# A change to a kernel

A Trainium2 kernel in raw Bass. Each change is traced through the code before it is run; then its result is given, and at the end why.

## The inputs

From the reference program:

~~~python
kernel_name = 'mk_hybrid_d2_jaxref_r8_92e97d'
~~~

The reference program's inputs, by name, type and shape:

~~~text
L0_attn_a_x_bld: float32 [2, 1024, 128]
L0_attn_a_Wq: float32 [128, 16, 64]
L0_attn_a_Wkv_down: float32 [128, 32]
L0_attn_a_Wk_up: float32 [32, 16, 64]
L0_attn_a_Wv_up: float32 [32, 16, 64]
L0_attn_a_Wout: float32 [16, 64, 128]
L0_attn_b_norm_w: float32 [128]
L0_attn_b_skip_w: float32 [256, 128]
L0_attn_b_in_w: float32 [256, 128]
L0_attn_b_conv_w: float32 [256, 4]
L0_attn_b_conv_b: float32 [256]
L0_attn_b_wd1: float32 [64, 256]
L0_attn_b_wd2: float32 [256, 64]
L0_attn_b_wd2_b: float32 [256]
L0_attn_b_wb: float32 [16, 256]
L0_attn_b_wc: float32 [16, 256]
L0_attn_b_A_log: float32 [256, 16]
L0_attn_b_W_D: float32 [256]
L0_attn_b_out_w: float32 [128, 256]
L0_ffn_W_fc: float32 [512, 128]
L0_ffn_W_proj: float32 [128, 512]
L1_attn_a_gamma: float32 [1, 1, 128]
L1_attn_a_beta: float32 [1, 1, 128]
L1_attn_a_w_qkv: float32 [128, 384]
L1_attn_a_w_out: float32 [128, 128]
L1_attn_a_b_out: float32 [128]
L1_attn_b_w_qkv: float32 [128, 384]
L1_attn_b_b_qkv: float32 [384]
L1_attn_b_w_proj: float32 [128, 128]
L1_attn_b_b_proj: float32 [128]
L1_ffn_Wg: float32 [8, 128, 512]
L1_ffn_Wu: float32 [8, 128, 512]
L1_ffn_Wd: float32 [8, 512, 128]
~~~

## The kernel

This version passes the check below. Parts that the changes do not touch are left out, as marked.

~~~python
from contextlib import ExitStack
import numpy as np
import concourse.bass as bass
from concourse import mybir
ALU = mybir.AluOpType
ACT = mybir.ActivationFunctionType
AX = mybir.AxisListType.X
F32 = mybir.dt.float32
F32R = mybir.dt.float32r
BF16 = mybir.dt.bfloat16
P = 128
B, L, D = 2, 1024, 128
T = B * L
NB = T // P
LB = L // P
EPS = 1e-5
MASKED = -3.0e38
AF_WORDS, AR_WORDS = 21 * 1024, 15616
def wait(eng, sem, n):
    if n > 0:
        eng.wait_ge(sem, n)
class Chain:
    def __init__(self, eng, sem):
        self.eng, self.sem, self.n = eng, sem, 0
# ... lines 25 to 28 left out
def mm3(pe, out, lhs, rhs, start=True, stop=True):
    (ah, al), (bh, bl) = lhs, rhs
    pe.matmul(out, ah, bh, start=start, stop=False)
    pe.matmul(out, ah, bl, start=False, stop=False)
    return pe.matmul(out, al, bh, start=False, stop=stop)
def f32(ap):
    return ap.bitcast(F32)
def build(nc, a, out, upto=8):
    ctx = ExitStack()
    with ctx:
        def sb(name, shape, dt=F32):
            return ctx.enter_context(nc.sbuf_tensor(name, shape, dt))
        def sem(name):
            return ctx.enter_context(nc.semaphore(name))
        ps = ctx.enter_context(nc.psum_tensor("ps", [P, 8, 512], F32))
        def bank(i, n=1):
            return ps[:, i:i + n, :].rearrange("p b c -> p (b c)")
        ident = sb("ident", [P, P])
        ident_bf = sb("ident_bf", [P, P], BF16)
        causal_bf = sb("causal_bf", [P, P], BF16)
        half_pow = sb("half_pow", [P, NB])
        ones_row = sb("ones_row", [1, P])
        X = sb("X", [P, NB, D])
        R = sb("R", [P, NB, D])
        XN = sb("XN", [P, NB, D])
# ... lines 54 to 62 left out
        AR = sb("AR", [P, AR_WORDS], F32R)
        def carver(arena, total):
            at = [0]
            def take(*shape):
                n = 1
                for s in shape:
                    n *= s
                lo = at[0]
                at[0] += n
                assert at[0] <= total, (at[0], total)
                v = arena[:, lo:lo + n]
                if len(shape) == 2:
                    v = v.rearrange("p (a b) -> p a b", a=shape[0])
                if len(shape) == 3:
                    v = v.rearrange("p (a b c) -> p a b c", a=shape[0], b=shape[1])
                return v
            return take
        chain_dve = sem("chain_dve")
        chain_act = sem("chain_act")
# ... lines 82 to 90 left out
        x_done = sem("x_done")
# ... lines 92 to 97 left out
        def ln_dve(dve, link, s, per_batch=None):
# ... lines 99 to 165 left out
        def xt(lo, n):
            return XH[:, lo:lo + n], XL[:, lo:lo + n]
        H0, HD, LD = 16, 64, 32
        G0 = H0 // 4
        tf, tr = carver(AF, AF_WORDS), carver(AR, AR_WORDS)
# ... lines 171 to 220 left out
        CH = [(u, c, min(4, qb + 1 - 4 * c)) for u, (hh, qb) in enumerate(STEPS) for c in range((qb + 4) // 4)]
        FIRST_CH = [next(i for i, x in enumerate(CH) if x[0] == u) for u in range(len(STEPS))] + [len(CH)]
        NU, NC = len(STEPS), len(CH)
# ... lines 224 to 238 left out
        def s0_pe(pe):
# ... lines 240 to 259 left out
            for b in range(B):
# ... lines 261 to 271 left out
                for g in range(G0):
# ... lines 273 to 281 left out
                    def scores(u):
                        hh, qb = STEPS[u]
                        if u >= 2:
                            pe.wait_ge(s0_e, NU * gg + u - 1)
                        for c in range((qb + 4) // 4):
                            n = min(4, qb + 1 - 4 * c) * P
                            o = bank(2 * (u % 2) + c)
                            pe.matmul(o[:, 0:n], qst[:, hh, P * qb:P * qb + P], kst[:, 512 * c:512 * c + n],
                                      start=True, stop=True)
                        pe.matmul(o[:, n - P:n], ident_bf[:, :], causal_bf[:, :], start=False, stop=True,
                                  skip_group_check=True).then_inc(s0_s, 1)
                    def turn(u):
                        pe.wait_ge(s0_e, NU * gg + u + 1)
                        for i in range(FIRST_CH[u], FIRST_CH[u + 1]):
                            _, c, n = CH[i]
# ... lines 297 to 302 left out
                    def pv(u):
                        hh, qb = STEPS[u]
                        for i in range(FIRST_CH[u], FIRST_CH[u + 1]):
                            _, c, n = CH[i]
                            k = NC * gg + i
                            copied(pe, k + 1)
                            for j in range(n):
                                kb = 4 * c + j
                                ins = pe.matmul(bank(6 + qb // 4)[LD * hh:LD * hh + LD, P * (qb % 4):P * (qb % 4) + P],
                                                lat_tok[:, kb, :], pt[:, k % 4, P * j:P * j + P],
                                                start=kb == 0, stop=kb == qb)
                            ins.then_inc(s0_pv, 1)
# ... lines 315 to 333 left out
        def s0_act(act, link):
# ... lines 335 to 339 left out
            for r in range(2):
                act.activation(a32.rearrange("p (j r) c -> p j r c", r=2)[:, :, r, :],
                               bank(5 + 2 * r)[:, 0:256].rearrange("p (j c) -> p j c", j=8), ACT.Copy,
                               scale=HD ** -0.5).then_inc(chain_act, 1)
# ... lines 344 to 355 left out
            for b in range(B):
# ... lines 357 to 362 left out
                for g in range(G0):
# ... lines 364 to 376 left out
                    for u, (hh, qb) in enumerate(STEPS):
# ... lines 378 to 383 left out
                        act.activation(pm[:, u % 2, 0:n], bank(2 * (u % 2), 2)[:, 0:n], ACT.Exp,
                                       bias=negm[:, u % 4:u % 4 + 1],
# ... lines 386 to 394 left out
        def s0_dve(dve, link):
# ... lines 396 to 403 left out
            for b in range(B):
# ... lines 405 to 410 left out
                for g in range(G0):
# ... lines 412 to 429 left out
                    for u, (hh, qb) in enumerate(STEPS):
# ... lines 431 to 434 left out
                        dve.tensor_reduce(negm[:, u % 4:u % 4 + 1], bank(2 * (u % 2), 2)[:, 0:n], AX, ALU.max,
                                          negate=True).then_inc(s0_m, 1)
# ... lines 437 to 448 left out
        tf, tr = carver(AF, AF_WORDS), carver(AR, AR_WORDS)
# ... lines 450 to 457 left out
        def spike_thresholds(steps=5, beta=0.9, threshold=1.0):
# ... lines 459 to 467 left out
            for k in range(1, steps + 1):
                lo, hi = f(0), f(4)
                while np.nextafter(lo, hi) < hi:
                    mid = f((lo + hi) / f(2))
                    lo, hi = (lo, mid) if spikes(mid) >= k else (mid, hi)
# ... lines 473 to 508 left out
        def down(pe, k, i):
            n = 4 * k + i
            pe.wait_ge(s1_h, 16 * k + 4 * i + 4)
            wait(pe, s1_yc, n - 1)
# ... lines 513 to 517 left out
        def s1_act(act, link, s):
# ... lines 519 to 523 left out
            for n in range(16 * k, 16 * k + 16):
                act.wait_ge(s1_z, n + 1)
                wait(act, s1_h, n - 1)
                act.activation(ffr[:, n % 2, :], bank(2 + n % 2), ACT.Relu).then_inc(s1_r, 1)
        def s1_dve(dve, link, s):
            k = s // 2
            dve.wait_ge(s1_fhi, k + 1)
            dve.tensor_tensor(fcT[1], bank(2), f32(fcT[0]), ALU.subtract).then_inc(s1_flo, 1)
            ln_dve(dve, link, s)
            def spikes(i):
# ... lines 534 to 539 left out
                for thr in THR[1:]:
                    link(dve.scalar_tensor_tensor(out=c, in0=y, scalar=thr, in1=c, op0=ALU.is_gt, op1=ALU.add))
                xs = X[:, 4 * i:4 * i + 4, :].rearrange("p t d -> p (t d)")
                dve.scalar_tensor_tensor(out=xs, in0=c, scalar=1.0 / len(THR), in1=xs, op0=ALU.mult,
                                         op1=ALU.add).then_inc(x_done, 1)
            for i in range(4):
                for c in range(FF):
# ... lines 547 to 550 left out
                    dve.scalar_tensor_tensor(out=ffh[:, i % 2, c, :], in0=bank(2 + n % 2), scalar=0.0,
                                             in1=ffr[:, n % 2, :], op0=ALU.max, op1=ALU.mult).then_inc(s1_h, 1)
                if i:
                    spikes(i - 1)
            spikes(3)
            dve.wait_ge(x_done, X_AFTER[s + 1])
        NE, FE = 8, 4
# ... lines 558 to 570 stand in the diff
        m_wl = sem("m_wl")
        m_gu = sem("m_gu")
        m_sg = sem("m_sg")
        m_h = sem("m_h")
        m_hh = sem("m_hh")
        m_hl = sem("m_hl")
        m_d = sem("m_d")
# ... lines 578 to 580 left out
        NT = 4
        PER = NE * NT * FE
        def moe_load(q, s):
            k = (s - 5) // 2
            q.wait_ge(x_done, X_AFTER[s])
            for e in range(NE):
                n = NE * k + e
                wait(q, m_wl, n - 1)
# ... lines 589 to 592 left out
                q.dma_start(w[:, 1024:WCOL].rearrange("p (c d) -> p c d", c=FE),
                            a["L1_ffn_Wd"][e].rearrange("(c p) d -> p c d", p=P)).then_inc(r, 16)
        def moe_weights(n):
            return mwh[n % 2], mwl[n % 2]
        def moe_pe(pe, s):
            k = (s - 5) // 2
            ln_pe(pe, s)
            def up(n):
                e, i, c = n // (NT * FE), n // FE % NT, n % FE
                m = PER * k + n
# ... lines 603 to 613 stand in the diff
                m = PER * k + n
                pe.wait_ge(m_hl, m + 1)
                wh, wl = moe_weights(NE * k + e)
# ... lines 617 to 634 stand in the diff
        def moe_act(act, link, s):
            k = (s - 5) // 2
            def split(n):
                act.wait_ge((m_w, m_w2)[n % 2], 48 * (n // 2 + 1))
                wait(act, m_d, NT * FE * (n - 1))
                act.activation(mwh[n % 2], mraw[:, n % 2, :], ACT.Copy).then_inc(m_wh, 1)
            split(NE * k)
            ln_act(act, link, s)
# ... lines 643 to 650 stand in the diff
                    split(NE * k + n // (NT * FE) + 1)
# ... lines 652 to 659 stand in the diff
                dve.wait_ge(m_wh, n + 1)
                dve.tensor_tensor(mwl[n % 2], mraw[:, n % 2, :], f32(mwh[n % 2]), ALU.subtract).then_inc(m_wl, 1)
# ... lines 662 to 673 stand in the diff
                    dve.tensor_tensor(macc[:, i, :], macc[:, i, :], o, ALU.add).then_inc(m_acc, 1)
            split(NE * k)
            ln_dve(dve, link, s)
# ... lines 677 to 684 stand in the diff
                    total(n // FE - 1)
                if n % (NT * FE) == 3 and n // (NT * FE) + 1 < NE:
                    split(NE * k + n // (NT * FE) + 1)
            finish(PER - 1)
            total(NE * NT - 1)
# ... lines 690 to 696 stand in the diff
        EG = P // NS
        NG = P // EG
        tf, tr = carver(AF, AF_WORDS), carver(AR, AR_WORDS)
        sw_raw = tf(EC, D)
        iw_raw = tf(EC, D)
        cw = tf(EC, KW)
        cb = tf(EC)
# ... lines 704 to 734 left out
        hc = ctx.enter_context(nc.sbuf_tensor("hc", [P, 2, L], F32))
# ... lines 736 to 803 left out
        def s2_pe(pe, s):
# ... lines 805 to 822 left out
            for b in range(B):
                wait(pe, x_done, X_AFTER[s] + b)
                for n in range(8):
                    kind, c, i = n // 4, n // 2 % 2, n % 2
# ... lines 827 to 874 left out
                k0 = b * EC * NG
# ... lines 876 to 890 left out
        def s2_act(act, link, s):
# ... lines 892 to 905 left out
            for b in range(B):
                wait(act, x_done, X_AFTER[s] + b)
                for n in range(8):
                    kind, c, i = n // 4, n // 2 % 2, n % 2
# ... lines 910 to 927 left out
                for n in range(4):
                    c, i = n // 2, n % 2
                    act.wait_ge(s2_z, 4 * b + n + 1)
                    act.activation(sp_e[:, c, 512 * i:512 * i + 512], bank(n), ACT.Abs,
                                   bias=db[:, c:c + 1]).then_inc(s2_ab, 1)
# ... lines 933 to 944 left out
                for k in range(EC * NG):
                    kk = b * EC * NG + k
                    G = k // NG * NG + ORDER[k % NG]
                    for i in range(2):
# ... lines 949 to 951 left out
                        act.activation(dA[:, kk % 2, 512 * i:512 * i + 512], bank(v % 3), ACT.Exp,
                                       scale=negA[:, G:G + 1]).then_inc(s2_dA, 1)
# ... lines 954 to 1018 left out
        tf, tr = carver(AF, AF_WORDS), carver(AR, AR_WORDS)
# ... lines 1020 to 1109 left out
        def s4_dve(dve, link, s):
            dve.wait_ge(s4_wh, 2)
            dve.tensor_tensor(w4l, w4_raw, f32(w4h), ALU.subtract).then_inc(s4_wl, 1)
            ln_dve(dve, link, s)
            for b in range(B):
                dve.wait_ge(s4_k, b + 1)
                dve.tensor_reduce(k4m[:, b:b + 1], bank(4, 2), AX, ALU.max, negate=True).then_inc(s4_m, 1)
# ... lines 1117 to 1122 left out
                dve.tensor_tensor(ctxm, bank(2)[:, 0:P], head_mask, ALU.mult).then_inc(s4_cm, 1)
                dve.wait_ge(s4_c, 3 * b + 2)
                dve.tensor_scalar(m2, bank(3)[:, 0:P], k4r[:, b:b + 1], HD4 ** -0.5, ALU.mult,
                                  ALU.mult).then_inc(s4_cm, 1)
                dve.wait_ge(s4_cm, 4 * b + 3)
                dve.tensor_tensor(g4l, bank(2)[:, 0:P], f32(g4h), ALU.subtract).then_inc(s4_cm, 1)
                dve.wait_ge(s4_y, b + 1)
                xb = X[:, LB * b:LB * b + LB, :].rearrange("p t d -> p (t d)")
                rb_ = R[:, LB * b:LB * b + LB, :].rearrange("p t d -> p (t d)")
                link(dve.tensor_tensor(xb, xb, bank(6, 2), ALU.add))
                dve.tensor_tensor(xb, xb, rb_, ALU.add).then_inc(x_done, 1)
                dve.wait_ge(x_done, X_AFTER[s] + b + 1)
# ... lines 1135 to 1315 stand in the diff
                bsrc = b6_raw[0:1, D * kind:D * kind + D].rearrange("p (x i d) -> p x i d", x=SS, i=HS)
                for x in range(SS):
                    w = SS * kind + x
                    act.activation(rep_h[:, w, :].rearrange("p (i c d) -> p i c d", i=HS, c=4),
                                   src[:, x].unsqueeze(2).to_broadcast([P, HS, 4, HD6]),
                                   ACT.Copy).then_inc(chain_act, 1)
                    act.activation(b6rep[0:1, w, :].rearrange("p (i c d) -> p i c d", i=HS, c=4),
                                   bsrc[:, x].unsqueeze(2).to_broadcast([1, HS, 4, HD6]),
                                   ACT.Copy).then_inc(chain_act, 1)
# ... lines 1325 to 1377 stand in the diff
                src = w6_raw[:, D * kind:D * kind + D].rearrange("p (x i d) -> p x i d", x=SS, i=HS)
                for x in range(SS):
                    w = SS * kind + x
                    ins = dve.tensor_tensor(rep_l[:, w, :].rearrange("p (i c d) -> p i c d", i=HS, c=4),
                                            src[:, x].unsqueeze(2).to_broadcast([P, HS, 4, HD6]),
                                            f32(rep_h[:, w, :]).rearrange("p (i c d) -> p i c d", i=HS, c=4),
                                            ALU.subtract)
                    if w < 2 * SS - 1:
                        ins.then_inc(chain_dve, 1)
                        link.n += 1
            ins.then_inc(s6_wl, 1)
# ... lines 1389 to 1456 stand in the diff
        DVE = {0: s0_dve, 1: s1_dve, 2: s2_dve, 3: s1_dve, 4: s4_dve, 5: moe_dve, 6: s6_dve, 7: moe_dve}
        POOL = {2: s2_pool, 4: s4_pool, 6: s6_pool}
        LOAD = {1: s1_load, 2: s2_load, 3: s1_load, 4: s4_load, 5: moe_load, 6: s6_load, 7: moe_load}
        X_AFTER = {1: 2, 2: 6, 3: 8, 4: 12, 5: 14, 6: 18, 7: 34, 8: 38}
        block = ctx.enter_context(nc.Block())
        @block.sync
        def _(sp):
            sp.dma_start(X[:, :, :], x_dram).then_inc(x_loaded, 16)
# ... lines 1465 to 1467 left out
            sp.wait_ge(x_done, X_AFTER[upto])
            sp.dma_start(out_dram, X[:, :, :]).then_inc(out_sem, 16)
            sp.wait_ge(out_sem, 16)
        @block.gpsimd
        def _(pool):
# ... lines 1473 to 1481 left out
            pool.memset(ones_row[:, :], 1.0).then_inc(consts_ready, 1)
# ... lines 1483 to 1487 left out
        def _(pe):
# ... lines 1489 to 1491 left out
        def _(act):
# ... lines 1493 to 1496 left out
        def _(dve):
# ... lines 1498 to 1521 left out
~~~

## The check

Each version is built for the chip and then run in the instruction-level simulator with its race detector on. The run must end, and the outputs must be finite and agree with the reference within bounds. A version can fail by a data race, a semaphore race, a deadlock, NaN or inf, wrong values, a read of memory that it has not written, or a refusal by the build. The simulator fills memory that was never written with NaN and refuses most reads of bytes that still belong to an earlier tile.

## Change 1, to the kernel above

~~~diff
--- before.py
+++ after.py
@@ -558,13 +558,13 @@
         tf, tr = carver(AF, AF_WORDS), carver(AR, AR_WORDS)
         WCOL = 3 * FE * P
         mraw = tf(2, WCOL)
-        msg = tf(2, 512)
-        mh = tf(2, 512)
+        msg = tf(3, 512)
+        mh = tf(3, 512)
         macc = tf(4, 512)
         mwh = [tr(WCOL), tr(WCOL)]
         mwl = [tr(WCOL), tr(WCOL)]
-        mhh = tr(2, 512)
-        mhl = tr(2, 512)
+        mhh = tr(3, 512)
+        mhl = tr(3, 512)
         m_w = sem("m_w")
         m_w2 = sem("m_w2")
         m_wh = sem("m_wh")
@@ -603,11 +603,11 @@
                 if n % (NT * FE) == 0:
                     pe.wait_ge(m_wl, NE * k + e + 1)
                 pe.wait_ge(ln_lo, 4 * s + i + 1)
-                wait(pe, m_h, m - 1)
+                wait(pe, m_h, m - 2)
                 wh, wl = moe_weights(NE * k + e)
                 for g in range(2):
                     o = 512 * g + P * c
-                    ins = mm3(pe, bank(2 * g + m % 2), (wh[:, o:o + P], wl[:, o:o + P]), xt(512 * i, 512))
+                    ins = mm3(pe, bank(3 * g + m % 3), (wh[:, o:o + P], wl[:, o:o + P]), xt(512 * i, 512))
                 ins.then_inc(m_gu, 1)
             def down_e(n):
                 e, i, c = n // (NT * FE), n // FE % NT, n % FE
@@ -617,18 +617,19 @@
                 o = 1024 + P * c
                 if c == 0:
                     wait(pe, m_acc, m // FE - 1)
-                mm3(pe, bank(4 + m // FE % 2), (wh[:, o:o + P], wl[:, o:o + P]),
-                    (mhh[:, m % 2, :], mhl[:, m % 2, :]), start=c == 0, stop=c == FE - 1).then_inc(m_d, 1)
+                mm3(pe, bank(6 + m // FE % 2), (wh[:, o:o + P], wl[:, o:o + P]),
+                    (mhh[:, m % 3, :], mhl[:, m % 3, :]), start=c == 0, stop=c == FE - 1).then_inc(m_d, 1)
             pe.wait_ge(ln_lo, 4 * s + 4)
             up(0)
+            up(1)
             for n in range(PER):
-                if n + 1 < PER:
-                    up(n + 1)
+                if n + 2 < PER:
+                    up(n + 2)
                 down_e(n)
             for i in range(NT):
                 pe.wait_ge(m_acc, NE * NT * (k + 1) - NT + i + 1)
                 for t in range(4):
-                    ins = pe.transpose(bank(6 + i % 2)[:, P * t:P * t + P], macc[:, i, P * t:P * t + P], ident[:, :])
+                    ins = pe.transpose(bank(i % 2)[:, P * t:P * t + P], macc[:, i, P * t:P * t + P], ident[:, :])
                 ins.then_inc(m_tr, 1)
                 if i == 1:
                     pe.wait_ge(x_done, X_AFTER[s] + 2)
@@ -643,8 +644,8 @@
             for n in range(PER):
                 m = PER * k + n
                 act.wait_ge(m_gu, m + 1)
-                wait(act, m_h, m - 1)
-                act.activation(msg[:, m % 2, :], bank(m % 2), ACT.Silu).then_inc(m_sg, 1)
+                wait(act, m_h, m - 2)
+                act.activation(msg[:, m % 3, :], bank(m % 3), ACT.Silu).then_inc(m_sg, 1)
                 if n:
                     hi(act, m - 1)
                 if n % (NT * FE) == 2 and n // (NT * FE) + 1 < NE:
@@ -652,8 +653,8 @@
             hi(act, PER * k + PER - 1)
         def hi(act, m):
             act.wait_ge(m_h, m + 1)
-            wait(act, m_d, m - 1)
-            act.activation(mhh[:, m % 2, :], mh[:, m % 2, :], ACT.Copy).then_inc(m_hh, 1)
+            wait(act, m_d, m - 2)
+            act.activation(mhh[:, m % 3, :], mh[:, m % 3, :], ACT.Copy).then_inc(m_hh, 1)
         def moe_dve(dve, link, s):
             k = (s - 5) // 2
             def split(n):
@@ -662,12 +663,12 @@
             def finish(n):
                 m = PER * k + n
                 dve.wait_ge(m_hh, m + 1)
-                dve.tensor_tensor(mhl[:, m % 2, :], mh[:, m % 2, :], f32(mhh[:, m % 2, :]),
+                dve.tensor_tensor(mhl[:, m % 3, :], mh[:, m % 3, :], f32(mhh[:, m % 3, :]),
                                   ALU.subtract).then_inc(m_hl, 1)
             def total(q):
                 e, i = q // NT, q % NT
                 dve.wait_ge(m_d, FE * (NE * NT * k + q + 1))
-                o = bank(4 + q % 2)
+                o = bank(6 + q % 2)
                 if e == 0:
                     dve.tensor_copy(macc[:, i, :], o).then_inc(m_acc, 1)
                 else:
@@ -677,8 +678,8 @@
             for n in range(PER):
                 m = PER * k + n
                 dve.wait_ge(m_sg, m + 1)
-                wait(dve, m_hl, m - 1)
-                dve.tensor_tensor(mh[:, m % 2, :], bank(2 + m % 2), msg[:, m % 2, :], ALU.mult).then_inc(m_h, 1)
+                wait(dve, m_hl, m - 2)
+                dve.tensor_tensor(mh[:, m % 3, :], bank(3 + m % 3), msg[:, m % 3, :], ALU.mult).then_inc(m_h, 1)
                 if n:
                     finish(n - 1)
                 if n % FE == 2 and n > FE:
@@ -690,7 +691,7 @@
             for i in range(NT):
                 dve.wait_ge(m_tr, NT * k + i + 1)
                 xs = X[:, 4 * i:4 * i + 4, :].rearrange("p t d -> p (t d)")
-                dve.tensor_tensor(xs, xs, bank(6 + i % 2), ALU.add).then_inc(x_done, 1)
+                dve.tensor_tensor(xs, xs, bank(i % 2), ALU.add).then_inc(x_done, 1)
             dve.wait_ge(x_done, X_AFTER[s + 1])
         E2, NS, DT, KW = 256, 16, 64, 4
         EC = E2 // P
@@ -1135,181 +1136,188 @@
         H6, HD6 = 16, 8
         HS = 4
         SS = H6 // HS
-        QH = 512
-        NQ = QH // P
         SUB = 64
         SC6 = HD6 ** -0.5
-        POOL_HEADS = 8
+        POOL_HEADS = 15
+        LAG = 4
+        TILES = [(g, kb) for g in range(NB) for kb in range(LB)]
+        NTI = len(TILES)
         tf, tr = carver(AF, AF_WORDS), carver(AR, AR_WORDS)
         w6_raw = tf(3 * D)
         b6_raw = tf(3 * D)
         wp6 = tf(SS, D)
         bp6 = tf(D)
         b6rep = tf(2 * SS, P)
-        bcol = tf(2 * SS, 2)
+        ones6 = tf(512)
         lo_q = tf(1)
         lo_k = tf(1)
-        sgn_q = tf(1)
-        sgn_k = tf(1)
         tmp6 = tf(2, 512)
-        mix6 = tf(2, 512)
-        v6 = tf(LB, H6 * 32)
-        e6 = tf(2, H6 * P)
-        p6 = tf(2, H6 * P)
+        v6 = tf(NB, P)
+        e6_a = tf(3, H6 * P)
+        p6_a = tf(2, H6 * P)
         z6 = tf(2, P)
+        lnz = tf(P)
         w6i = tf(2, P)
         ot6 = tf(2, 512)
-        zero6 = tf(HS, P)
         rep_h = tr(2 * SS, P)
         rep_l = tr(2 * SS, P)
         wv_h, wv_l = tr(P), tr(P)
         hi6 = tr(2, 512)
-        k6 = tr(SS, L)
-        q6 = tr(SS, HS * QH)
+        k6 = tr(SS, T)
+        q6 = tr(2, SS * HS * P)
         negm6 = ctx.enter_context(nc.sbuf_tensor("negm6", [P, 4, SUB], BF16))
+        e6 = [e6_a[:, 0, :], e6_a[:, 1, :], e6_a[:, 2, :], XN[:, :, :].rearrange("p t d -> p (t d)")]
+        p6 = [p6_a[:, 0, :], p6_a[:, 1, :], hc[:, :, :].rearrange("p a b -> p (a b)")]
         s6_w = sem("s6_w")
         s6_z = sem("s6_z")
         s6_wp = sem("s6_wp")
         s6_wh = sem("s6_wh")
         s6_wl = sem("s6_wl")
-        s6_b = sem("s6_b")
-        s6_bc = sem("s6_bc")
-        s6_m = sem("s6_m")
         s6_pr = sem("s6_pr")
         s6_tmp = sem("s6_tmp")
         s6_hi = sem("s6_hi")
         s6_st = sem("s6_st")
-        s6_v = sem("s6_v")
-        s6_vc = sem("s6_vc")
         s6_s = sem("s6_s")
         s6_max = sem("s6_max")
         s6_sub = sem("s6_sub")
         s6_e = sem("s6_e")
+        s6_zs = sem("s6_zs")
         s6_wi = sem("s6_wi")
         s6_pd = sem("s6_pd")
         s6_pp = sem("s6_pp")
         s6_pv = sem("s6_pv")
         s6_ot = sem("s6_ot")
         s6_o = sem("s6_o")
-        NPASS = B * (L // QH)
-        def projections(b):
-            keys = [(1, x, i) for x in range(SS) for i in range(2)]
-            return keys
+        def kv_jobs(b):
+            return [("k", b, x, i) for x in range(SS) for i in range(2)] + [("v", b, i) for i in range(2)]
+        JOBS = [(job, None) for job in kv_jobs(0) + [("q", 0)]]
+        for g in range(NB - 1):
+            JOBS.append((("q", g + 1), LB * g + 2))
+            rest = kv_jobs(1)
+            if 1 <= g <= 5:
+                JOBS.append((rest[2 * g - 2], LB * g + 4))
+                JOBS.append((rest[2 * g - 1], LB * g + 6))
+        JOBS = [(n, job, at) for n, (job, at) in enumerate(JOBS)]
+        FIRST_JOBS = [j for j in JOBS if j[2] is None]
+        JOBS_AT = {at: (n, job) for n, job, at in JOBS if at is not None}
+        def jobs_before(t):
+            return sum(1 for _, _, at in JOBS if at is None or at < t)
+        def job_bank(n, at):
+            return bank(n % 2) if at is None else bank(6 + (at // LB + 1) % 2)
         def s6_load(q, s):
             q.wait_ge(x_done, X_AFTER[s])
             q.dma_start(w6_raw, a["L1_attn_b_w_qkv"]).then_inc(s6_w, 16)
             q.dma_start(b6_raw[0:1], a["L1_attn_b_b_qkv"].rearrange("(a d) -> a d", a=1)).then_inc(s6_w, 16)
             q.dma_start(bp6[0:1], a["L1_attn_b_b_proj"].rearrange("(a d) -> a d", a=1)).then_inc(s6_w, 16)
-            q.wait_ge(s6_z, 2)
+            q.wait_ge(s6_z, 4)
             for i in range(HS):
                 q.dma_start(wp6[32 * i:32 * i + HD6, :, :],
                             a["L1_attn_b_w_proj"].rearrange("(x i d) c -> i d x c", x=SS, i=HS)[i]).then_inc(s6_wp, 16)
-        TILES = [(qt, kb) for qt in range(NQ) for kb in range(LB)]
-        NTI = len(TILES)
-        def proj_list(p):
-            b, half = p // 2, p % 2
-            keys = [(1, x, i) for x in range(SS) for i in range(2)] if half == 0 else []
-            return keys + [(0, x, half) for x in range(SS)]
-        PROJ_AT = [sum(len(proj_list(k)) for k in range(p)) for p in range(NPASS + 1)]
         def s6_pool(pool, link, s):
             pool.wait_ge(x_done, X_AFTER[s])
             pool.memset(wp6, 0.0).then_inc(s6_z, 1)
             pool.memset(q6.rearrange("p a b -> p (a b)").bitcast(F32), 0.0).then_inc(s6_z, 1)
-            pool.memset(v6, 0.0).then_inc(s6_z, 1)
-            for p in range(NPASS):
-                for t, (qt, kb) in enumerate(TILES):
-                    m = NTI * p + t
-                    pool.wait_ge(s6_wi, m + 1)
-                    wait(pool, s6_pv, m - 1)
-                    n = POOL_HEADS
-                    pool.tensor_tensor(p6[:, m % 2, 0:n * P].rearrange("p (h q) -> p h q", h=n),
-                                       e6[:, m % 2, 0:n * P].rearrange("p (h q) -> p h q", h=n),
-                                       w6i[:, m % 2, :].unsqueeze(1).to_broadcast([P, n, P]),
-                                       ALU.mult).then_inc(s6_pp, 1)
+            pool.memset(ot6, 0.0).then_inc(s6_z, 1)
+            pool.memset(ones6[0:1], 1.0).then_inc(s6_z, 1)
+            for m in range(NTI):
+                pool.wait_ge(s6_wi, m + 1)
+                wait(pool, s6_pv, m - 2)
+                n = POOL_HEADS
+                pool.tensor_tensor(p6[m % 3][:, 0:n * P].rearrange("p (h q) -> p h q", h=n),
+                                   e6[m % 4][:, 0:n * P].rearrange("p (h q) -> p h q", h=n),
+                                   w6i[:, m % 2, :].unsqueeze(1).to_broadcast([P, n, P]),
+                                   ALU.mult).then_inc(s6_pp, 1)
         def s6_pe(pe, s):
-            pe.wait_ge(s6_bc, 1)
-            for x in range(2 * SS):
-                ins = pe.matmul(bank(2)[:, 2 * x:2 * x + 2], b6rep[0:1, x, :], ones_row[0:1, 0:2], start=True,
-                                stop=True)
-            ins.then_inc(s6_b, 1)
             ln_pe(pe, s)
             pe.wait_ge(s6_wl, 2)
-            pe.wait_ge(s6_z, 3)
-            pe.wait_ge(s6_wp, 16 * HS)
+            pe.wait_ge(s6_z, 4)
             pe.wait_ge(ln_lo, 4 * s + 4)
-            pe.wait_ge(s6_bc, 2)
-            for p in range(NPASS):
-                b, half = p // 2, p % 2
-                if p:
-                    pe.wait_ge(s6_e, 2 * NTI * p)
-                for n, (kind, x, i) in enumerate(proj_list(p)):
-                    m = PROJ_AT[p] + n
-                    wait(pe, s6_tmp, m - 1)
-                    w = SS * kind + x
-                    mm3(pe, bank(m % 2), (rep_h[:, w, :], rep_l[:, w, :]),
-                        xt(L * b + 512 * i, 512)).then_inc(s6_pr, 1)
-                if half == 0:
-                    for t in range(LB):
-                        o = bank(2 + t // 4)[:, P * (t % 4):P * (t % 4) + P]
-                        mm3(pe, o, xt(L * b + P * t, P), (wv_h, wv_l), stop=False)
-                        ins = pe.matmul(o, ones_row[0:1, :], b6_raw[0:1, 2 * D:3 * D], start=False, stop=True)
-                    ins.then_inc(s6_v, 1)
-                pe.wait_ge(s6_st, PROJ_AT[p + 1])
-                pe.wait_ge(s6_vc, b + 1)
-                def scores(j):
-                    qt, kb = TILES[j // 2]
-                    m = 2 * NTI * p + j
-                    wait(pe, s6_e, m - 2)
+            def make(n, job, at):
+                wait(pe, s6_tmp, n - 1 if at is None else n)
+                if at is not None and job[0] == "q":
+                    wait(pe, x_done, X_AFTER[s] + at // LB)
+                o = job_bank(n, at)
+                if job[0] == "k":
+                    _, b, x, i = job
+                    mm3(pe, o, (rep_h[:, SS + x, :], rep_l[:, SS + x, :]), xt(L * b + 512 * i, 512), stop=False)
+                    ins = pe.matmul(o, b6rep[0:1, SS + x, :], ones6[0:1, :], start=False, stop=True)
+                elif job[0] == "v":
+                    _, b, i = job
+                    for t in range(4):
+                        oo = o[:, P * t:P * t + P]
+                        mm3(pe, oo, xt(L * b + 512 * i + P * t, P), (wv_h, wv_l), stop=False)
+                        ins = pe.matmul(oo, ones6[0:1, 0:P], b6_raw[0:1, 2 * D:3 * D], start=False, stop=True)
+                else:
                     for x in range(SS):
-                        q = q6[:, x, :].rearrange("p (i q) -> p i q", i=HS)
-                        q0 = P * qt + SUB * (j % 2)
-                        ins = pe.matmul(bank(2 * (m % 3) + x // 2)[:, 256 * (x % 2):256 * (x % 2) + 256],
-                                        k6[:, x, P * kb:P * kb + P], q[:, :, q0:q0 + SUB],
-                                        start=x % 2 == 0, stop=True, skip_group_check=True)
-                    ins.then_inc(s6_s, 1)
-                def subtract(j):
-                    m = 2 * NTI * p + j
-                    pe.wait_ge(s6_max, m + 1)
-                    for h in range(2):
-                        ins = pe.matmul(bank(2 * (m % 3) + h).rearrange("p (h q) -> p h q", h=8), ident_bf[:, :],
-                                        negm6[:, m % 4, :].unsqueeze(1).to_broadcast([P, 8, SUB]), start=False,
-                                        stop=True, skip_group_check=True)
-                    ins.then_inc(s6_sub, 1)
-                def pv(t):
-                    qt, kb = TILES[t]
-                    m = NTI * p + t
+                        oo = o[:, P * x:P * x + P]
+                        mm3(pe, oo, (rep_h[:, x, :], rep_l[:, x, :]), xt(P * job[1], P), stop=False)
+                        ins = pe.matmul(oo, b6rep[0:1, x, :], ones6[0:1, 0:P], start=False, stop=True)
+                ins.then_inc(s6_pr, 1)
+            for n, job, at in FIRST_JOBS:
+                make(n, job, at)
+            def scores(j):
+                g, kb = TILES[j // 2]
+                if j % (2 * LB) == 0:
+                    pe.wait_ge(s6_st, jobs_before(LB * g))
+                wait(pe, s6_e, j - 2)
+                k0 = L * (g // LB) + P * kb
+                for x in range(SS):
+                    q = q6[:, g % 2, :].rearrange("p (x i q) -> p x i q", x=SS, i=HS)[:, x]
+                    q0 = SUB * (j % 2)
+                    ins = pe.matmul(bank(2 * (j % 3) + x // 2)[:, 256 * (x % 2):256 * (x % 2) + 256],
+                                    k6[:, x, k0:k0 + P], q[:, :, q0:q0 + SUB],
+                                    start=x % 2 == 0, stop=True, skip_group_check=True)
+                ins.then_inc(s6_s, 1)
+            def subtract(j):
+                pe.wait_ge(s6_max, j + 1)
+                for h in range(2):
+                    ins = pe.matmul(bank(2 * (j % 3) + h).rearrange("p (h q) -> p h q", h=8), ident_bf[:, :],
+                                    negm6[:, j % 4, :].unsqueeze(1).to_broadcast([P, 8, SUB]), start=False,
+                                    stop=True, skip_group_check=True)
+                ins.then_inc(s6_sub, 1)
+            def project(g):
+                pe.wait_ge(s6_ot, g + 1)
+                o = bank(6 + g % 2)[:, 0:P]
+                for x in range(SS):
+                    pe.matmul(o, ot6[:, g % 2, P * x:P * x + P], wp6[:, x, :], start=x == 0, stop=False)
+                pe.matmul(o, ones_row[0:1, :], bp6[0:1, :], start=False, stop=True).then_inc(s6_o, 1)
+            def pv(m, part):
+                g, kb = TILES[m]
+                if part == 0:
                     pe.wait_ge(s6_pp, m + 1)
                     pe.wait_ge(s6_pd, m + 1)
                     if kb == 0:
-                        wait(pe, x_done, X_AFTER[s] + m // LB - 1)
-                    for x in range(SS):
-                        for i in range(HS):
-                            h = HS * x + i
-                            ins = pe.matmul(bank(6 + m // LB % 2)[32 * i:32 * i + 32, P * x:P * x + P],
-                                            v6[:, kb, 32 * h:32 * h + 32], p6[:, m % 2, P * h:P * h + P],
-                                            start=kb == 0 and x == 0, stop=kb == LB - 1, skip_group_check=True)
+                        wait(pe, s6_tmp, jobs_before(m))
+                        wait(pe, x_done, X_AFTER[s] + g - 1)
+                for x in (2 * part, 2 * part + 1):
+                    for i in range(HS):
+                        h = HS * x + i
+                        ins = pe.matmul(bank(6 + g % 2)[32 * i:32 * i + HD6, P * x:P * x + P],
+                                        v6[:, LB * (g // LB) + kb, HD6 * h:HD6 * h + HD6],
+                                        p6[m % 3][:, P * h:P * h + P],
+                                        start=kb == 0 and x == 0, stop=kb == LB - 1, skip_group_check=True)
+                if part == 1:
                     ins.then_inc(s6_pv, 1)
-                def project(g):
-                    pe.wait_ge(s6_ot, g + 1)
-                    o = bank(6 + g % 2)[:, 0:P]
-                    for x in range(SS):
-                        pe.matmul(o, ot6[:, g % 2, P * x:P * x + P], wp6[:, x, :], start=x == 0, stop=False)
-                    pe.matmul(o, ones_row[0:1, :], bp6[0:1, :], start=False, stop=True).then_inc(s6_o, 1)
-                scores(0)
-                scores(1)
-                for j in range(2 * NTI):
-                    subtract(j)
-                    if j + 2 < 2 * NTI:
-                        scores(j + 2)
-                    t = j // 2 - 2
-                    if j % 2 and t >= 0:
-                        pv(t)
-                        if t % LB == LB - 1:
-                            project(NQ * p + t // LB)
-                pv(NTI - 2)
-                pv(NTI - 1)
-                project(NQ * p + NQ - 1)
+                    if kb == 0 and m:
+                        project(g - 1)
+                    if m in JOBS_AT:
+                        make(*JOBS_AT[m], m)
+                    if m == NTI - 1:
+                        project(g)
+            pe.wait_ge(s6_wp, 16 * HS)
+            scores(0)
+            scores(1)
+            for j in range(2 * NTI):
+                subtract(j)
+                if j + 2 < 2 * NTI:
+                    scores(j + 2)
+                if j // 2 >= LAG:
+                    pv(j // 2 - LAG, j % 2)
+            for m in range(NTI - LAG, NTI):
+                pv(m, 0)
+                pv(m, 1)
         def s6_act(act, link, s):
+            act.preload_act_table_set("natural_log_exp_and_others")
             act.wait_ge(s6_w, 48)
             for kind in range(2):
                 src = w6_raw[:, D * kind:D * kind + D].rearrange("p (x i d) -> p x i d", x=SS, i=HS)
@@ -1325,53 +1333,57 @@
                     link.n += 2
             link(act.activation(wv_h, w6_raw[:, 2 * D:3 * D], ACT.Copy))
             act.sem_inc(s6_wh, 1)
-            act.sem_inc(s6_bc, 1)
             ln_act(act, link, s)
-            act.wait_ge(s6_b, 1)
-            act.activation(bcol[:, 0:SS, :], bank(2)[:, 0:2 * SS].rearrange("p (x a) -> p x a", a=2), ACT.Copy,
-                           scale=SC6).then_inc(chain_act, 1)
-            link.n += 1
-            link(act.activation(bcol[:, SS:, :], bank(2)[:, 2 * SS:4 * SS].rearrange("p (x a) -> p x a", a=2),
-                                ACT.Copy))
-            act.sem_inc(s6_bc, 1)
-            for p in range(NPASS):
-                b, half = p // 2, p % 2
-                for n, (kind, x, i) in enumerate(proj_list(p)):
-                    m = PROJ_AT[p] + n
-                    act.wait_ge(s6_pr, m + 1)
-                    wait(act, s6_st, m - 1)
-                    act.activation(tmp6[:, m % 2, :], bank(m % 2), ACT.Identity,
-                                   bias=bcol[:, SS * kind + x, 0:1],
-                                   scale=SC6 if kind == 0 else 1.0).then_inc(s6_tmp, 1)
-                    act.wait_ge(s6_tmp, m + 1)
-                    act.activation(hi6[:, m % 2, :], tmp6[:, m % 2, :], ACT.Copy).then_inc(s6_hi, 1)
-                if half == 0:
-                    act.wait_ge(s6_v, b + 1)
-                    for i in range(2):
-                        ins = act.activation(
-                            v6[:, 4 * i:4 * i + 4, :].rearrange("p t (h c) -> p t h c", h=H6)[:, :, :, 0:HD6],
-                            bank(2 + i).rearrange("p (t h d) -> p t h d", t=4, h=H6), ACT.Copy)
-                        if i == 0:
-                            link(ins)
-                    ins.then_inc(s6_vc, 1)
-                for j in range(2 * NTI):
-                    m = 2 * NTI * p + j
-                    act.wait_ge(s6_sub, m + 1)
-                    if j % 2 == 0:
-                        wait(act, s6_pp, m // 2 - 1)
-                        wait(act, s6_pd, m // 2 - 1)
-                    o = e6[:, m // 2 % 2, :].rearrange("p (h q) -> p h q", h=H6)
-                    q0 = SUB * (j % 2)
-                    act.activation(o[:, :, q0:q0 + SUB], bank(2 * (m % 3), 2).rearrange("p (h q) -> p h q", h=H6),
-                                   ACT.Exp).then_inc(s6_e, 1)
-                    t = j // 2 - 2
-                    if j % 2 and t >= 0 and t % LB == LB - 1:
-                        flush(act, NQ * p + t // LB)
-                flush(act, NQ * p + NQ - 1)
-        def flush(act, g):
-            act.wait_ge(s6_pv, LB * (g + 1))
-            wait(act, s6_o, g - 1)
-            act.activation(ot6[:, g % 2, :], bank(6 + g % 2), ACT.Copy).then_inc(s6_ot, 1)
+            def take(n, job, at):
+                act.wait_ge(s6_pr, n + 1)
+                o = job_bank(n, at)
+                if job[0] == "v":
+                    act.activation(v6[:, LB * job[1] + 4 * job[2]:LB * job[1] + 4 * job[2] + 4, :].rearrange(
+                        "p t d -> p (t d)"), o, ACT.Copy).then_inc(s6_tmp, 1)
+                    act.sem_inc(s6_hi, 1)
+                    return
+                wait(act, s6_st, n - 1)
+                act.activation(tmp6[:, n % 2, :], o, ACT.Copy,
+                               scale=SC6 if job[0] == "q" else 1.0).then_inc(s6_tmp, 1)
+                act.wait_ge(s6_tmp, n + 1)
+                act.activation(hi6[:, n % 2, :], tmp6[:, n % 2, :], ACT.Copy).then_inc(s6_hi, 1)
+            for n, job, at in FIRST_JOBS:
+                take(n, job, at)
+            def invert(m):
+                act.wait_ge(s6_zs, m + 1)
+                link(act.activation(lnz, z6[:, m % 2, :], ACT.Ln))
+                wait(act, s6_pp, m - 1)
+                wait(act, s6_pd, m - 1)
+                act.activation(w6i[:, m % 2, :], lnz, ACT.Exp, scale=-1.0).then_inc(s6_wi, 1)
+            def flush(g):
+                act.wait_ge(s6_pv, LB * (g + 1))
+                act.wait_ge(s6_z, 4)
+                wait(act, s6_o, g - 1)
+                for i in range(HS):
+                    r = 32 * i
+                    act.activation(ot6[r:r + HD6, g % 2, :], bank(6 + g % 2)[r:r + HD6],
+                                   ACT.Copy).then_inc(chain_act if i < HS - 1 else s6_ot, 1)
+                link.n += HS - 1
+            for j in range(2 * NTI):
+                act.wait_ge(s6_sub, j + 1)
+                if j % 2 == 0:
+                    wait(act, s6_pp, j // 2 - 3)
+                    wait(act, s6_pd, j // 2 - 3)
+                o = e6[j // 2 % 4].rearrange("p (h q) -> p h q", h=H6)
+                q0 = SUB * (j % 2)
+                act.activation(o[:, :, q0:q0 + SUB], bank(2 * (j % 3), 2).rearrange("p (h q) -> p h q", h=H6),
+                               ACT.Exp).then_inc(s6_e, 1)
+                if j % 2 == 0 and j >= 4:
+                    invert(j // 2 - 2)
+                m = j // 2 - LAG
+                if j % 2 and m >= 0:
+                    if m % LB == LB - 1:
+                        flush(m // LB)
+                    if m in JOBS_AT:
+                        take(*JOBS_AT[m], m)
+            invert(NTI - 2)
+            invert(NTI - 1)
+            flush(NB - 1)
         def s6_dve(dve, link, s):
             dve.wait_ge(s6_wh, 1)
             for kind in range(2):
@@ -1389,68 +1401,68 @@
             dve.tensor_tensor(wv_l, w6_raw[:, 2 * D:3 * D], f32(wv_h), ALU.subtract).then_inc(s6_wl, 1)
             idq = ident[:, :].rearrange("p (i r) -> p i r", i=HS)[:, :, 16:32]
             idk = ident[:, :].rearrange("p (i r) -> p i r", i=2 * HS)[:, :, 8:16]
-            link(dve.tensor_reduce(lo_q, idq, mybir.AxisListType.XY, ALU.add))
-            link(dve.tensor_reduce(lo_k, idk, mybir.AxisListType.XY, ALU.add))
-            link(dve.tensor_scalar(sgn_q, lo_q, -2.0, 1.0, ALU.mult, ALU.add))
-            link(dve.tensor_scalar(sgn_k, lo_k, -2.0, 1.0, ALU.mult, ALU.add))
+            link(dve.tensor_reduce(lo_q, idq, mybir.AxisListType.XY, ALU.add, negate=True))
+            link(dve.tensor_reduce(lo_k, idk, mybir.AxisListType.XY, ALU.add, negate=True))
             ln_dve(dve, link, s)
-            dve.wait_ge(s6_z, 2)
-            for p in range(NPASS):
-                b, half = p // 2, p % 2
-                if p:
-                    dve.wait_ge(s6_s, 2 * NTI * p)
-                for n, (kind, x, i) in enumerate(proj_list(p)):
-                    m = PROJ_AT[p] + n
-                    lo, sgn = (lo_q, sgn_q) if kind == 0 else (lo_k, sgn_k)
-                    dve.wait_ge(s6_hi, m + 1)
-                    link(dve.tensor_scalar(mix6[:, m % 2, :], f32(hi6[:, m % 2, :]), sgn, None, ALU.mult))
-                    if kind == 1:
-                        dve.scalar_tensor_tensor(out=k6[:, x, 512 * i:512 * i + 512], in0=tmp6[:, m % 2, :],
-                                                 scalar=lo, in1=mix6[:, m % 2, :], op0=ALU.mult,
-                                                 op1=ALU.add).then_inc(s6_st, 1)
-                    else:
-                        for j in range(HS):
-                            r = slice(32 * j, 32 * j + 32)
-                            ins = dve.scalar_tensor_tensor(out=q6[r, x, QH * j:QH * j + QH], in0=tmp6[r, m % 2, :],
-                                                           scalar=lo[r], in1=mix6[r, m % 2, :], op0=ALU.mult,
-                                                           op1=ALU.add)
-                            if j < HS - 1:
-                                ins.then_inc(chain_dve, 1)
-                                link.n += 1
-                        ins.then_inc(s6_st, 1)
-                def maxima(j):
-                    m = 2 * NTI * p + j
-                    dve.wait_ge(s6_s, m + 1)
-                    wait(dve, s6_sub, m - 3)
-                    dve.tensor_reduce(negm6[:, m % 4, :],
-                                      bank(2 * (m % 3), 2).rearrange("p (h q) -> p q h", h=H6), AX, ALU.max,
-                                      negate=True).then_inc(s6_max, 1)
-                def normalise(t):
-                    m = NTI * p + t
-                    dve.wait_ge(s6_e, 2 * m + 2)
-                    e = e6[:, m % 2, :].rearrange("p (h q) -> p h q", h=H6)
-                    link(dve.tensor_reduce(z6[:, m % 2, :], e6[:, m % 2, :].rearrange("p (h q) -> p q h", h=H6), AX,
-                                           ALU.add))
-                    wait(dve, s6_pp, m - 1)
-                    dve.reciprocal(w6i[:, m % 2, :], z6[:, m % 2, :]).then_inc(s6_wi, 1)
-                    dve.wait_ge(s6_wi, m + 1)
-                    wait(dve, s6_pv, m - 1)
-                    n = H6 - POOL_HEADS
-                    dve.tensor_tensor(p6[:, m % 2, POOL_HEADS * P:].rearrange("p (h q) -> p h q", h=n),
-                                      e[:, POOL_HEADS:, :], w6i[:, m % 2, :].unsqueeze(1).to_broadcast([P, n, P]),
-                                      ALU.mult).then_inc(s6_pd, 1)
-                def add(g):
-                    dve.wait_ge(s6_o, g + 1)
-                    dve.tensor_tensor(X[:, g, :], X[:, g, :], bank(6 + g % 2)[:, 0:P], ALU.add).then_inc(x_done, 1)
-                for j in range(2 * NTI):
-                    maxima(j)
-                    if j % 2 == 0 and j >= 2:
-                        normalise(j // 2 - 1)
-                    t = j // 2 - 3
-                    if j % 2 and t >= 0 and t % LB == LB - 1:
-                        add(NQ * p + t // LB)
-                normalise(NTI - 1)
-                add(NQ * p + NQ - 1)
+            dve.wait_ge(s6_z, 4)
+            def stack(n, job, at):
+                dve.wait_ge(s6_hi, n + 1)
+                if job[0] == "v":
+                    dve.sem_inc(s6_st, 1)
+                elif job[0] == "k":
+                    _, b, x, i = job
+                    dve.scalar_tensor_tensor(out=k6[:, x, L * b + 512 * i:L * b + 512 * i + 512],
+                                             in0=f32(hi6[:, n % 2, :]), scalar=lo_k, in1=tmp6[:, n % 2, :],
+                                             op0=ALU.mult, op1=ALU.add).then_inc(s6_st, 1)
+                else:
+                    g = job[1]
+                    wait(dve, s6_s, 2 * LB * (g - 1))
+                    for i in range(HS):
+                        r = slice(32 * i, 32 * i + 32)
+                        o = q6[r, g % 2, :].rearrange("p (x i q) -> p x i q", x=SS, i=HS)[:, :, i, :]
+                        ins = dve.scalar_tensor_tensor(
+                            out=o, in0=f32(hi6[r, n % 2, :]).rearrange("p (x q) -> p x q", x=SS), scalar=lo_q[r],
+                            in1=tmp6[r, n % 2, :].rearrange("p (x q) -> p x q", x=SS), op0=ALU.mult, op1=ALU.add)
+                        ins.then_inc(chain_dve if i < HS - 1 else s6_st, 1)
+                    link.n += HS - 1
+            for n, job, at in FIRST_JOBS:
+                stack(n, job, at)
+            def maxima(j):
+                dve.wait_ge(s6_s, j + 1)
+                wait(dve, s6_sub, j - 3)
+                dve.tensor_reduce(negm6[:, j % 4, :], bank(2 * (j % 3), 2).rearrange("p (h q) -> p q h", h=H6), AX,
+                                  ALU.max, negate=True).then_inc(s6_max, 1)
+            def denominators(m):
+                dve.wait_ge(s6_e, 2 * m + 2)
+                wait(dve, s6_wi, m - 1)
+                dve.tensor_reduce(z6[:, m % 2, :], e6[m % 4].rearrange("p (h q) -> p q h", h=H6), AX,
+                                  ALU.add).then_inc(s6_zs, 1)
+            def normalise(m):
+                dve.wait_ge(s6_wi, m + 1)
+                wait(dve, s6_pv, m - 2)
+                n = H6 - POOL_HEADS
+                e = e6[m % 4].rearrange("p (h q) -> p h q", h=H6)
+                dve.tensor_tensor(p6[m % 3][:, POOL_HEADS * P:].rearrange("p (h q) -> p h q", h=n),
+                                  e[:, POOL_HEADS:, :], w6i[:, m % 2, :].unsqueeze(1).to_broadcast([P, n, P]),
+                                  ALU.mult).then_inc(s6_pd, 1)
+            def add(g):
+                dve.wait_ge(s6_o, g + 1)
+                dve.tensor_tensor(X[:, g, :], X[:, g, :], bank(6 + g % 2)[:, 0:P], ALU.add).then_inc(x_done, 1)
+            for j in range(2 * NTI):
+                maxima(j)
+                if j % 2 and j >= 3:
+                    denominators(j // 2 - 1)
+                    if j >= 5:
+                        normalise(j // 2 - 2)
+                    m = j // 2 - LAG - 1
+                    if m > 0 and m % LB == 0:
+                        add(m // LB - 1)
+                    if m in JOBS_AT:
+                        stack(*JOBS_AT[m], m)
+            denominators(NTI - 1)
+            normalise(NTI - 2)
+            normalise(NTI - 1)
+            add(NB - 1)
             dve.wait_ge(x_done, X_AFTER[s + 1])
         PE = {0: s0_pe, 1: s1_pe, 2: s2_pe, 3: s1_pe, 4: s4_pe, 5: moe_pe, 6: s6_pe, 7: moe_pe}
         ACTS = {0: s0_act, 1: s1_act, 2: s2_act, 3: s1_act, 4: s4_act, 5: moe_act, 6: s6_act, 7: moe_act}
~~~

### Trace

1. Hunks in order.
- MoE buffers: `msg`, `mh`, `mhh`, `mhl` go from 2 to 3 slots.
- MoE PE: gate banks 0-2, up banks 3-5, down banks 6-7; `up` runs two ahead; final transposes use banks 0-1.
- MoE ACT/DVE: waits on `m_h`, `m_d`, `m_hl` move from m-1 to m-2, indices to `% 3`.
- Stage 6 buffers: `v6` compact, `e6` four slots (the fourth is `XN`), `p6` three slots (the third is `hc`), `q6` two slots, new `ones6`, `lnz`; `bcol`, `mix6`, `zero6` and the `sgn` columns go.
- Stage 6 schedule: one loop of 128 tiles, with projections as `JOBS` (11 first jobs, the rest placed by `at`), `LAG = 4`.
- Stage 6 load/pool: four memsets, `s6_z` to 4, 15 heads on Pool.
- Stage 6 PE: `make`, `scores`, `subtract`, `project`, `pv` in two parts.
- Stage 6 ACT: `take`, `invert` by Ln and Exp, `flush` on 8-row slices.
- Stage 6 DVE: `stack`, `maxima`, `denominators`, `normalise`, `add`.

2. MoE space. AF holds 3072+1536+1536+2048 = 8192 of 21504 words. AR holds 4×1536+2×1536 = 9216 of 15616. Both fit.

3. MoE ring depth. Can `up(3)` overwrite banks 0 and 3 early? It waits `m_h` >= 1, so product 0 has read bank 3, and that product waited `m_sg` >= 1, so Silu 0 has read bank 0. `msg` slot 0 is covered by the same count. `hi(3)` waits `m_d` >= 1, so `down_e(0)` is done with `mhh` slot 0, and `finish(3)` follows `m_hh` >= 4. The DVE product 3 waits `m_hl` >= 1, after both readers of `mh` slot 0. The ring closes.

4. MoE weights and progress. `up(16)` is issued at n=14 and needs `m_wl` >= 2. ACT splits expert 1 at n=2 and DVE at n=3, so it comes. At expert e the ACT split waits `m_d` >= 16e; `down_e(16e-1)` precedes `up(16e+2)` on PE, and its `m_hl` comes from `finish(16e-1)` at DVE n=16e. No cycle. The last trip, n=127, has no `up`. Transposes into banks 0 and 1 wait on final `m_acc`, which follows every gate read; i=2 follows `X_AFTER[s] + 2`. Closed.

5. Stage 6 space. AF: 384+384+512+128+1024+512+1+1+1024+2048+6144+4096+256+128+256+1024 = 17922 of 21504. AR: 1024+1024+256+1024+8192+4096 = 15616, exactly the limit, and the assertion is `<=`. It builds.

6. `XN` and `hc` as slots. `XN` is 16×128 = 2048 words and `hc` 2×1024 = 2048, matching 16×128. `e6[3]` is first written at j=6 of stage 6, whose layernorm uses `R`; the last to read `XN` is stage 4, which has ended. `hc` belongs to stage 2. Closed.

7. Narrow PV outputs. Rows 32i..32i+8 start at legal column tiles. With `start` at kb=0, x=0, the Trainium skill's PSUM page says that the bits of the bank are cleared over each quadrant written; x=1..3 then overwrite clear columns. Rows 8..31 of each quadrant are never read, since `flush` copies 8 rows and Pool zeroed `ot6`. Closed.

8. Banks 6 and 7. `project(g-1)` is issued after pv of m=8g and waits `s6_ot` >= g. The q job at 8g+2 uses the other bank after `x_done` reaches `X_AFTER[s]` + g, so `add(g-1)` has read it. Later jobs wait `s6_tmp` >= n. At m=8g, PE waits `jobs_before(m)` on `s6_tmp` and `add(g-2)`. Closed.

9. `s6_hi` on v jobs. `take` attaches `s6_tmp` to the v copy and then issues `act.sem_inc(s6_hi, 1)` with no `link`. Job 7 (k) attaches `s6_hi` to its `hi6` copy; job 8 (v) raises the same semaphore from a separate instruction. Does anything wait for copy 7 first? `s6_pr` >= 9 needs only PE, which waited `s6_tmp` >= 7. The Trainium skill's PSUM page warns that a standalone sequencer increment is not a completion signal. DVE's wait `s6_hi` >= 8 for job 7 might therefore be met early. Whether `sem_inc` is modelled that way is not printed, so this stays a possible fault.

10. Job numbering. `kv_jobs(0)` gives 8+2 = 10, plus ("q", 0): 11 first jobs, n=0..10. Loop g=0 adds q1 at 2. g=1 adds q2 at 10, then kv jobs at 12 and 14. g=2 adds 18, 20, 22, and so on up to g=5.

11. When PE makes them. `pv(j // 2 - LAG, j % 2)` calls `make` in part 1 of tile m, so at j = 2(m+4)+1: at=2 at j=13, at=10 at j=29, at=12 at j=33, at=14 at j=37.

12. When scores need them. `scores(j)` at j%16==0 runs `pe.wait_ge(s6_st, jobs_before(LB * g))`, and is issued at loop trip j-2. Group 1: `scores(16)` at trip 14 waits `jobs_before(8)` = 11+1 = 12; at=2 was made at trip 13, and ACT and DVE reach `take` and `stack` for m=2 at j=13 (ACT: 13//2-4 = 2) and j=15 (DVE: 15//2-5 = 2). Can DVE reach j=15? `maxima(14)` and `maxima(15)` need `s6_s` 15 and 16. `scores(15)` is issued at PE trip 13, inside the loop before that trip's `pv`, so they come. DVE's trip 15 also needs `denominators(6)` (`s6_e` >= 14, exp 13, `subtract(13)`, issued) and `normalise(5)` (`s6_wi` >= 6, from `invert(5)` at ACT j=14, which first needs `s6_sub` >= 15; `subtract(14)` precedes `scores(16)` at PE trip 14). Group 1 passes.

13. Group 2: at PE trip 30 `scores(32)` has TILES[16] = (2, 0) and waits `jobs_before(16)`. Jobs with at<16 are 11 first ones and those at 2, 10, 12, 14, giving 15. PE has by then made 11+2 = 13. The jobs at 12 and 14 stand at PE trips 33 and 37, behind this wait in PE's own program.

14. Can `s6_st` reach 15 otherwise? Its increments are one per `stack(n, ...)`, and `stack` waits `s6_hi` >= n+1, which `take` raises only after `s6_pr` >= n+1, which only `make` raises. Job 13 has no `s6_pr`, so `s6_st` stops at 13. ACT then starves on `s6_sub`, DVE on `s6_s`, Pool on `s6_wi`. No timing changes this.

15. Remaining places. `invert` waits `s6_pp` and `s6_pd` at m-1 before refilling `w6i`; `denominators` waits `s6_wi` >= m-1 before refilling `z6`. `p6` slot reuse waits `s6_pv` >= m-2 on both Pool and DVE. `q6` reuse waits `s6_s` >= 16(g-1), all scores of group g-2. These close.

16. Weighing. The MoE part holds. In stage 6 the unlinked `sem_inc` on `s6_hi` (step 9) comes earlier in time, but depends on how the increment is treated. The wait for 15 with only 13 jobs issued (steps 13 and 14) is certain on every schedule. The forecast is a hang at the first scores of group 2, with a semaphore race as the lesser alternative.

Verdict before the run: it deadlocks (chance of passing: 4 in 100).

### Result

The version failed with a semaphore race.

~~~text
SemaphoreRace: Activation (I-19711) increments semaphore 211:s6_hi from 8 to 9 and is not ordered after DVE (I-26315)'s wait for it >= 8, which can be met by Activation (I-19708) (incremented it to 8) and also by this update: on hardware the wait may pass after either.
~~~

## Trying a fix

Step 9: I-19711 is the v job's `act.sem_inc(s6_hi, 1)`, 8 to 9; I-19708 is job 7's `hi6` copy; I-26315 is DVE's wait. The increment must follow that copy. DVE's `sem_inc(s6_st, 1)` shares the slip; steps 13 and 14's wait needs only its own q job.

~~~diff
--- before.py
+++ after.py
@@ -1259,5 +1259,5 @@
                 g, kb = TILES[j // 2]
                 if j % (2 * LB) == 0:
-                    pe.wait_ge(s6_st, jobs_before(LB * g))
+                    pe.wait_ge(s6_st, jobs_before(LB * (g - 1) + 3))
                 wait(pe, s6_e, j - 2)
                 k0 = L * (g // LB) + P * kb
@@ -1341,4 +1341,6 @@
                     act.activation(v6[:, LB * job[1] + 4 * job[2]:LB * job[1] + 4 * job[2] + 4, :].rearrange(
                         "p t d -> p (t d)"), o, ACT.Copy).then_inc(s6_tmp, 1)
+                    act.wait_ge(s6_tmp, n + 1)
+                    wait(act, s6_hi, n)
                     act.sem_inc(s6_hi, 1)
                     return
@@ -1409,4 +1411,5 @@
                 dve.wait_ge(s6_hi, n + 1)
                 if job[0] == "v":
+                    wait(dve, s6_st, n)
                     dve.sem_inc(s6_st, 1)
                 elif job[0] == "k":
~~~

Each bare increment now follows every earlier count on its semaphore, and both new waits name work already issued by the same engine. The scores of group 2 wait for 13 jobs, which PE has made by trip 29; group 8 still counts every key job, the last standing at 42. No buffer grows. The remaining risk is a fault later in stage 6 or in stage 7 that the stop concealed. Chance of passing: 77 in 100.

The patched version failed with a data race.

~~~text
RaceCondition: Single-core race (core 0)
WRITE(AF) without proper synchronization with prior op READ(AF) which is Activation instruction #1800, but this WRITE is only synchronized with Activation instructions through #1799.
Prior Instruction I-21461 : ACT Activation wait:S[s6_pd]>=124 out=[dt.float32@AF_set+16770:[[21504, 128], [1, 128]]] in=[dt.float32@AF_set+16514:[[21504, 128], [1, 128]], 0, -1, 0] func=ActivationFunctionType.Exp  update:S[s6_wi]++1
Current Instruction I-21465 : ACT Activation wait:S[s6_zs]>=127 out=[dt.float32@AF_set+16514:[[21504, 128], [1, 128]]] in=[dt.float32@AF_set+16258:[[21504, 128], [1, 128]], 0, 1, 0] func=ActivationFunctionType.Ln  update:S[chain_act]++1
~~~

### A second try, on top of the first

The first fault is gone: the run now reaches the end of stage 6, and a race the semaphore fault hid shows. I-21461 is the Exp of `invert(125)`, which reads `lnz`; I-21465 is the Ln of `invert(126)`, which overwrites that single buffer. Inside the loop, `subtract(2m+4)` follows `maxima(2m+4)`, hence `normalise(m - 1)`, which waits for `s6_wi` >= m: this covers the previous Exp. After the loop no such exponential stands between the two. `s6_zs` >= 127 comes from `denominators(126)`, which waits only `s6_wi` >= 125, the Exps of tiles 0 to 124. `invert(127)` has the same gap over the Exp of 126. The change's shared `lnz` set it off. ACT must wait for its own m earlier Exps before each Ln, which covers loop and tail alike.

~~~diff
--- before.py
+++ after.py
@@ -1353,4 +1353,5 @@
                 take(n, job, at)
             def invert(m):
+                wait(act, s6_wi, m)
                 act.wait_ge(s6_zs, m + 1)
                 link(act.activation(lnz, z6[:, m % 2, :], ACT.Ln))
~~~

The wait counts m Exps that ACT has already issued, so it cannot close a cycle, and the next increment of `s6_wi` comes after it in ACT's own program. It orders every overwrite of `lnz` after the previous read, in the loop and at tiles 126 and 127. No space changes. Stage 6 had only its tail left; that tail, stage 7 and the numerical bounds remain untested. Chance of passing: 85 in 100.

The patched version passed the check.

The run confirms the patch on every check; on a chip it was not run. It cures both races. In the tail, each Ln now waits for the previous Exp; in the loop that order was already there. The `s6_tmp` wait goes beyond the first message's need, and no run tested the `s6_st` wait or the `scores` count alone. In the first forecast, "both new waits" miscounts three, and "the last standing at 42" is wrong: the last key job stands at 38.

## Why change 1 failed

The deciding rule: an increment that a wait does not count, but by which it can also be met, is safe only when ordered after that wait, or after the increments that it counts. Job 8's bare increment was neither. The Trainium skill's PSUM page gives the hardware side: the sequencer waits for dispatch only, so on a chip DVE could read slot 1 of `hi6` before job 7's copy lands (not run). Before the change v had its own `s6_v` and `s6_vc`, and every count on `s6_hi` and `s6_st` rode on an engine instruction.

The second fault's rule: a compute instruction may rewrite a buffer only after the last read of it by an earlier instruction is known to be complete, and the check asks this of two such instructions of one engine as well. Before the change there was no `lnz`: DVE took the reciprocal straight from `z6`.

The trace in hindsight. Step 9 found the pair but left it "a possible fault", saying that the treatment of `sem_inc` "is not printed". Step 16 then ranked it below the hang. The check names a semaphore race as a failure of its own, and missing order is enough for one: no unlucky timing is needed. The first jobs also run before any `scores`, so this fault is met first.

The hang of steps 13 and 14 recounts correctly, though the first run stopped before it and no run showed it. The patched version lacks it: `jobs_before(LB * (g - 1) + 3)` gives `jobs_before(11)` = 13 for group 2.

Step 15 closed `invert` on `w6i` and `z6` but never looked at the single-slot `lnz`. The second run showed that race, and only in the tail, where the order that the loop lends is missing.

Step 4 gives a false reason for the last MoE transposes. The `m_acc` count that tile 0 waits for comes from `total(28)` at DVE's n=118, before the last products, so it does not follow every gate read. The conclusion still holds: PE has by then passed `down_e(127)`, whose `m_hl` wait follows the last product and so the last Silu.

To carry over. When a bare `sem_inc` joins a semaphore that engine instructions also raise on completion, check it against each wait that does not count it but can also be met by it: it must be ordered after that wait, or after the increments that the wait counts. The same holds for any other increment by which such a wait can also be met. Treat a missing order in the first jobs as a failure that comes ahead of a later certain hang. Check a single-slot buffer again in the calls after the loop.
